# A change to a kernel

A Trainium2 kernel in raw Bass. Each change is traced through the code before it is run; then its result is given, and at the end why.

## The inputs

From the reference program:

~~~python
kernel_name = 'mk_gnn_preln_d4_gnn_r32_9e9c52'
~~~

The reference program's inputs, by name, type and shape:

~~~text
x: float32 [3125, 32]
src: int32 [103125]
dst: int32 [103125]
edge_attr_2: float32 [103125, 2]
edge_attr_3: float32 [103125, 3]
L0_gnn_w: float32 [4, 32, 32]
L0_gnn_fc_w: float32 [1, 64]
L0_gnn_fc_b: float32 [1]
L0_gnn_bias: float32 [32]
L1_gnn_W1_l: float32 [32, 64]
L1_gnn_b1: float32 [64]
L1_gnn_W1_r: float32 [32, 64]
L1_gnn_W2_l: float32 [64, 32]
L1_gnn_b2: float32 [32]
L1_gnn_W2_r: float32 [64, 32]
L2_gnn_g: float32 [32, 96]
L2_gnn_mu: float32 [3, 2]
L2_gnn_sigma: float32 [3, 2]
L2_gnn_root: float32 [32, 32]
L2_gnn_bias: float32 [32]
L3_gnn_stn1_w: float32 [125, 1, 64]
L3_gnn_stn1_b: float32 [64]
L3_gnn_stn2_w: float32 [125, 64, 64]
L3_gnn_stn2_b: float32 [64]
L3_gnn_stn3_w: float32 [64, 64]
L3_gnn_stn3_b: float32 [64]
L3_gnn_stn4_w: float32 [64, 3]
L3_gnn_stn4_b: float32 [3]
L3_gnn_conv_w: float32 [125, 32, 32]
L3_gnn_conv_b: float32 [32]
~~~

## The kernel

This version passes the check below. Parts that the changes do not touch are left out, as marked.

~~~python
from contextlib import ExitStack
import concourse.bass as bass
from concourse import mybir
F32 = mybir.dt.float32
I32 = mybir.dt.int32
BF16 = mybir.dt.bfloat16
ALU = mybir.AluOpType
ACT = mybir.ActivationFunctionType
AX = mybir.AxisListType
P = 128
N = 3125
E = 103125
NB = -(-N // P)
NP = NB * P
NH = NB + 1
HB = 13
STEPS = E // (HB * P) + 1
# ... lines 18 to 21 left out
TB = 32
GROUP = 16
HI = NB * 8
WIDE = NP // 4
# ... lines 26 to 30 left out
        self.name, self.chunk, self.words, self.blocks = name, chunk, words, blocks
        self.block_tiles = block_tiles
        self.pairs, self.odd = divmod(blocks, 2)
        self.turns = (self.pairs + self.odd, self.pairs)
# ... lines 35 to 46 left out
    def step(self, ins):
        ins.then_inc(self.sem, 1)
        self.n += 1
        self.eng.wait_ge(self.sem, self.n)
# ... lines 51 to 77 left out
def stage_setup(nc, g, ins):
    R = g.R
    with ExitStack() as c:
        sb = lambda name, shape, dt: c.enter_context(nc.sbuf_tensor(name, shape, dt))
# ... lines 82 to 98 left out
        copied = sem("su_copied")
# ... lines 100 to 162 left out
def stage_histogram(nc, g):
    keys = ("src",)
    k, two = g.R.key, range(2)
    with ExitStack() as c:
        sb = lambda name, shape, dt: c.enter_context(nc.sbuf_tensor(name, shape, dt))
# ... lines 168 to 175 left out
        with nc.Block() as block:
# ... lines 177 to 184 left out
            def _(dve):
# ... lines 186 to 193 left out
                def half(step, slot):
                    cols = bass.ds(step * HB, HB)
# ... lines 196 to 217 left out
        sb = lambda name, shape, dt: c.enter_context(nc.sbuf_tensor(f"{name}_{o.name}", shape, dt))
# ... lines 219 to 265 left out
def stage_sort(nc, g, o):
    W = o.words
    A = W - 1
    with ExitStack() as c:
        sb = lambda name, shape, dt: c.enter_context(nc.sbuf_tensor(f"so_{o.name}_{name}", shape, dt))
        ps = lambda name, shape: c.enter_context(nc.psum_tensor(f"so_{o.name}_{name}", shape, F32))
# ... lines 272 to 301 left out
        with nc.Block() as block:
# ... lines 303 to 322 left out
            def _(dve):
                ch = Chain(dve, steps)
                def digits(step, b, turn, first):
                    cols = bass.ds(step * HB, HB)
# ... lines 327 to 341 left out
                def places(step, b, turn, first):
                    cols = bass.ds(step * HB, HB)
# ... lines 344 to 432 left out
def stage_spread(nc, g, name, rows, width, marks, to, scattered=None, by_word=False):
    o = g.R
    per = o.chunks // P
    with ExitStack() as c:
        sb = lambda nm, shape: c.enter_context(nc.sbuf_tensor(f"{name}_{nm}", shape, F32))
        ps = lambda nm, shape: c.enter_context(nc.psum_tensor(f"{name}_{nm}", shape, F32))
        keep, marked = sb("keep", [P, per]), sb("marked", [P, per, width])
        if by_word:
            words = sb("spread", [P, width, per])
            spread, to_v, from_v = words.rearrange("p w f -> p f w"), to.rearrange("w (p f) -> p w f", p=P), words[:]
        else:
            spread = sb("spread", [P, per, width])
            to_v, from_v = to.rearrange("(p f) w -> p (f w)", p=P), spread[:].rearrange("p f w -> p (f w)")
        whole, ends, goes_on = sb("whole", [P, 1]), sb("ends", [P, width]), sb("goes_on", [P, width])
        goes_on_t, held_t, before = sb("goes_on_t", [width, P]), sb("held_t", [width, P + 1]), sb("before", [P, width])
# ... lines 448 to 451 left out
        loaded, steps, parts, turned, held, back, spreads, stored = (
# ... lines 453 to 492 left out
def collect_rows(pool, o, sums, to, got, blocks=range(NB)):
# ... lines 494 to 497 left out
def stage_collect(nc, g, name, o, sums, to, ahead=None):
# ... lines 499 to 507 left out
def stage_dense(nc, g, name, src, k, width, dst, weight_parts, collect=None):
    per = P // k
# ... lines 510 to 513 left out
    blocks = lambda q: min(per, NB - q * per)
    with ExitStack() as c:
        sb = lambda nm, shape, dt=F32: c.enter_context(nc.sbuf_tensor(f"{name}_{nm}", shape, dt))
        sem = lambda nm: new_sem(nc, c, f"{name}_{nm}")
        wide = sb("wide", [per * k, per * width])
        cols = sb("cols", [per * k, groups, P])
        ps_t = [c.enter_context(nc.psum_tensor(f"{name}_ps_t{i}", [per * k, wave, P], F32)) for i in range(RING)]
        ps_o = [c.enter_context(nc.psum_tensor(f"{name}_ps_o{i}", [P, wave, per * width], F32)) for i in range(RING)]
        zeroed, loaded, turned, copied, done, taken = (
            sem(n) for n in ("zeroed", "loaded", "turned", "copied", "done", "taken"))
        with nc.Block() as block:
# ... lines 525 to 553 left out
            def _(pe):
# ... lines 555 to 573 left out
                pe.wait_ge(loaded, 16 * per * len(weight_parts))
# ... lines 575 to 579 left out
            def _(act):
                for n, qs in enumerate(waves):
# ... lines 582 to 588 left out
                    last.then_inc(copied, 1)
# ... lines 590 to 604 left out
        sb = lambda nm, shape: c.enter_context(nc.sbuf_tensor(f"{name}_{nm}", shape, F32))
# ... lines 606 to 609 left out
def stage_attention_inputs(nc, g, ins):
    with ExitStack() as c:
        sb = lambda name, shape, dt=F32: c.enter_context(nc.sbuf_tensor(name, shape, dt))
# ... lines 613 to 618 left out
        with nc.Block() as block:
# ... lines 620 to 623 left out
            def _(sp):
                sp.dma_start(w[:], ins["L0_gnn_w"].rearrange("h f o -> f h o")).then_inc(loaded, 16)
                sp.dma_start(fc[:], ins["L0_gnn_fc_w"].to_broadcast([F, 2 * F])).then_inc(loaded, 16)
                sp.dma_start(g.fc_b[:], ins["L0_gnn_fc_b"].rearrange("(a b) -> a b", a=1).to_broadcast([P, 1])).then_inc(loaded, 16)
# ... lines 628 to 638 left out
def stage_attention_tables(nc, g, ins):
    with ExitStack() as c:
        sb = lambda name, shape, dt=F32: c.enter_context(nc.sbuf_tensor(name, shape, dt))
# ... lines 642 to 644 left out
        steps, made, stored = sem("a1_steps"), sem("a1_made"), sem("a1_stored")
        with nc.Block() as block:
            @block.sync
            def _(sp):
                sp.wait_ge(made, 1)
# ... lines 650 to 652 left out
            def _(dve):
# ... lines 654 to 659 left out
                dve.sem_inc(made, 1)
def stage_attention_spline(nc, g, weights, sums64):
    o = g.R
    C8, S, V = o.per_tile, o.chunk, o.vb
    W, parts = 4 * (F + 1), V // P
    with ExitStack() as c:
        sb = lambda name, shape, dt=F32: c.enter_context(nc.sbuf_tensor(f"at_{name}", shape, dt))
# ... lines 667 to 670 left out
        near = [sb(f"near{b}", [P, C8]) for b in two]
# ... lines 672 to 677 left out
        spread = sb("spread", [P, TB, 4, C8])
        sums = sb("sums", [F + 1, 4, TB, C8])
        keep, upto = ([sb(f"{n}{b}", [4, V]) for b in two] for n in ("keep", "upto"))
        pair = [sb(f"pair{b}", [4, 2, V]) for b in two]
        line, fade = ([p[:, k, :] for p in pair] for k in two)
        both = sb("both", [F + 1, 4, 2, V])
        factor, decay = both[:, :, 0, :], both[:, :, 1, :]
        run = [sb(f"run{b}", [F + 1, 4, V]) for b in two]
        rows = [sb(f"rows{b}", [P, parts, W]) for b in two]
        bank = [c.enter_context(nc.psum_tensor(f"at_bank{k}", [P, 512], F32)) for k in range(8)]
# ... lines 688 to 696 left out
        factors_in, differences, exps, made, scanned, rows_turned, rows_copied, seen = (
            sem(n) for n in ("factors_in", "differences", "exps", "made", "scanned", "rows_turned", "rows_copied", "seen"))
        steps, taken, terms = sem("steps"), sem("taken"), sem("terms")
        turned, shifts, probs, turned_back, spreads, summed, copied = (
            sem(n) for n in ("turned", "shifts", "probs", "turned_back", "spreads", "summed", "copied"))
        rec_v = o.rec.rearrange("(p t) w -> p t w", p=P)
        sl = Spline(nc, c, g, "p_2", 64, 64, sums64, shared=(rec, far, F + 5, far_in, 16 * TB))
        outer_view = lambda k: bank[k][0:sl.K, :].rearrange("k (t f c) -> k t f c", f=sl.fin, c=sl.CR)
        sl.ps_outer = [[outer_view(2 * q + r) for r in two] for q in range(3)]
        sl.ps_out = bank[7][:, 0:V]
        sl.ps_by_chunk = bank[7][:, V:V + parts * sl.fout].rearrange("p (q o) -> p q o", o=sl.fout)
        lead, rest = range(2), range(2, sl.XS)
        with nc.Block() as block:
            @block.sync
            def _(sp):
                def load_rec(n, b):
                    sp.dma_start(rec[b][:], rec_v[:, bass.ds(n * TB, TB), :]).then_inc(rec_in[b], 16)
                def load_near(n, b):
                    sp.dma_start(near[b][:], g.near_rows[bass.ds(n * P, P), :]).then_inc(near_in[b], 16)
# ... lines 716 to 724 left out
                def factors(n, b, turn):
                    cols = bass.ds(n * V, V)
                    sp.wait_ge(top_out[b], turn * 16 + 32)
                    sp.dma_start(line[b].rearrange("h (t c) -> h t c", c=C8),
                                 g.top[bass.ds(n * P, P), :].rearrange("(t h) c -> h t c", h=4)).then_inc(line_in[b], 16)
                    sp.dma_start(keep[b][:], o.keep[cols].rearrange("(a v) -> a v", a=1).to_broadcast([4, V])).then_inc(line_in[b], 16)
                    sp.wait_ge(made, n + 1)
                    sp.dma_start(g.factor[:, :, cols], pair[b][:]).then_inc(factors_out[b], 16)
                    sp.wait_ge(factors_out[b], turn * 16 + 16)
                    sp.dma_start(both[:], g.factor[:, :, cols].unsqueeze(0).to_broadcast([F + 1, 4, 2, V])).then_inc(factors_in, 16)
# ... lines 735 to 743 left out
            def _(pool):
                def gather(i, b, reused=True):
# ... lines 746 to 750 left out
                    for t in range(TB):
                        pool.indirect_dma_start(out=far[b][:, t, :], out_offset=None, in_=g.att_table[:, :],
                                                in_offset=bass.IndirectOffsetOnAxis(ap=rec[b][:, t, 0:1], axis=0)).then_inc(far_in[b], 16)
# ... lines 754 to 761 left out
            def _(pe):
# ... lines 763 to 767 left out
                def turn_rows(n, b):
                    pe.wait_ge(scanned, n + 1)
# ... lines 770 to 776 left out
                def one(n, b, first=False):
# ... lines 778 to 788 left out
                    pe.wait_ge(copied, n + 1)
# ... lines 790 to 808 left out
            def _(dve):
                dve.sem_inc(shifts, 1)
                ch = Chain(dve, steps)
                def join(n, b, first):
                    dve.wait_ge(factors_in, n * 16 + 16)
                    dve.wait_ge(copied, n + 2)
# ... lines 815 to 823 left out
                    dve.sem_inc(scanned, 1)
                def factors(n, b, turn):
# ... lines 826 to 833 left out
                    nc.vector.tensor_mul(fade[b], fade[b], keep[b][:]).then_inc(made, 1)
# ... lines 835 to 837 left out
                def one(n, b, turn, first=False, second=False):
# ... lines 839 to 845 left out
                    nc.vector.tensor_sub(shifted[:], leaky[:], top[b][:].unsqueeze(2).to_broadcast([P, C8, S])).then_inc(shifts, 1)
# ... lines 847 to 850 left out
                    nc.vector.tensor_mul(spread[:], ps_prob.unsqueeze(3).to_broadcast([P, TB, 4, C8]),
                                         o.mask[:].unsqueeze(1).unsqueeze(1).to_broadcast([P, TB, 4, C8])).then_inc(spreads, 1)
# ... lines 853 to 869 left out
            def _(act):
                sl.begin_scalar(act)
                act.sem_inc(copied, 1)
# ... lines 873 to 877 left out
                def store_rows(n, b, turn):
                    act.wait_ge(rows_turned, n + 2)
                    act.wait_ge(rows_out[b], turn * 16 + 16)
                    nc.scalar.copy(rows[b][:], ps_rows).then_inc(rows_copied, 1)
                    act.wait_ge(rows_copied, n + 2)
                    act.dma_start(g.att_sums[bass.ds(n * V, V), :].rearrange("(q p) w -> p q w", p=P), rows[b][:]).then_inc(rows_out[b], 16)
                def one(n, b, turn, first=False):
                    act.wait_ge(far_in[b], turn * (16 * TB) + 16 * TB)
                    act.wait_ge(turned, n + 1)
                    nc.scalar.copy(term[:], far[b][:, :, F + 1:F + 5]).then_inc(terms, 1)
# ... lines 888 to 890 left out
                    act.dma_start(g.top[bass.ds(n * P, P), :], top[b][:]).then_inc(top_out[b], 16)
                    act.wait_ge(summed, n + 2)
                    if not first:
                        act.wait_ge(scanned, n)
# ... lines 895 to 897 left out
                    last.then_inc(copied, 1)
# ... lines 899 to 913 left out
                store_rows(o.blocks - 1, (o.blocks - 1) % 2, (o.blocks - 1) // 2)
                sl.store_rows(act, o.blocks - 1)
                sl.end_scalar(act)
                for b in two:
                    act.wait_ge(rows_out[b], 16 * o.turns[b] + 16)
                    act.wait_ge(top_out[b], 16 * o.turns[b] + 16)
def stage_attention_mean(nc, g, got, normed):
    with ExitStack() as c:
        weight = c.enter_context(nc.sbuf_tensor("am_weight", [P, NB, 4], F32))
        steps = new_sem(nc, c, "am_steps")
        with nc.Block() as block:
            @block.vector
            def _(dve):
# ... lines 927 to 930 left out
                ch.step(nc.vector.scalar_tensor_tensor(weight[:], g.degree[g.R.key][:, 0:NB].unsqueeze(2).to_broadcast([P, NB, 4]), 1.0,
                                                       weight[:], ALU.min, ALU.mult))
                ch.step(nc.vector.tensor_mul(normed[:].rearrange("p b (h f) -> p b h f", f=F), v[:, :, :, 0:F],
                                             weight[:].unsqueeze(3).to_broadcast([P, NB, 4, F])))
class Spline:
    def __init__(self, nc, c, g, name, fin, fout, sums, near=None, shared=None):
        o = g.R
        self.nc, self.g, self.o, self.fin, self.fout, self.sums = nc, g, o, fin, fout, sums
        self.near, self.shared = near, shared
        self.C8, self.V = o.per_tile, o.vb
        self.G = P // fout if fin > 1 else 1
        self.RG = 2 if shared is not None else 1
# ... lines 943 to 953 stand in the diff
        sb = lambda nm, shape, dt=F32: c.enter_context(nc.sbuf_tensor(f"{name}_{nm}", shape, dt))
        sem = lambda nm: new_sem(nc, c, f"{name}_{nm}")
        K, J, C8, V = self.K, self.J, self.C8, self.V
        self.w = sb("w", [K, J, fout])
        if shared is None:
            self.rec = [sb(f"rec{b}", [P, TB, o.words], I32) for b in range(self.bufs)]
            self.far, self.col = [sb(f"far{b}", [P, TB, width]) for b in range(self.bufs)], 0
            self.loaded, self.loads = [sem(f"loaded{b}") for b in range(self.bufs)], 16 * (1 + (near is not None))
# ... lines 962 to 968 stand in the diff
        self.basis = [sb(f"basis{k}", [P, self.HT, K]) for k in range(2)]
        self.third = sb("third", [P, TB, 5]) if fin == 1 else None
# ... lines 971 to 978 stand in the diff
            self.gathered = [rows_sem(nc, f"{name}_gathered{b}") for b in range(self.bufs)]
        self.const, self.keep_in, self.out = sem("const"), sem("keep_in"), sem("out")
        self.shifts, self.positions, self.bases, self.spreads = sem("shifts"), sem("positions"), sem("bases"), sem("spreads")
        self.products, self.outers, self.made, self.scanned = sem("products"), sem("outers"), sem("made"), sem("scanned")
        self.turned, self.copied, self.seen = sem("turned"), sem("copied"), sem("seen")
        self.rec_v = o.rec.rearrange("(p t) w -> p t w", p=P)
        self.keep_v = o.keep.rearrange("(a v) -> a v", a=1)
    def banks(self, c, name):
        ps = lambda nm, shape: c.enter_context(self.nc.psum_tensor(f"{name}_{nm}", shape, F32))
        if self.fin > 1:
            self.ps_outer = [[ps(f"ps_outer{k}{r}", [self.K, self.BT, self.fin, self.CR]) for r in range(self.RG)] for k in range(3)]
        else:
# ... lines 991 to 997 stand in the diff
    def begin_sync(self, sp, weights):
        sp.dma_start(self.w[:], weights).then_inc(self.const, 16)
    def load(self, sp, m, b):
        sp.dma_start(self.rec[b][:], self.rec_v[:, bass.ds(m * TB, TB), :]).then_inc(self.loaded[b], 16)
        if self.near is not None:
            sp.dma_start(self.shift[b][:], self.near[bass.ds(m * self.V, self.V), :].rearrange("(t c) d -> c t d", c=self.C8)).then_inc(self.loaded[b], 16)
    def begin_vector(self, dve, ch):
        nc = self.nc
        ends = 3.0e38
        for k, (lo, hi) in enumerate(((ends, 0.0), (-ends, 0.0), (0.0, 0.0), (0.0, -ends), (0.0, ends))):
            nc.vector.memset(self.lows[:, k:k + 1], float(k - 1))
            nc.vector.memset(self.highs[:, k:k + 1], float(k + 1))
            nc.vector.memset(self.floor[:, k:k + 1], lo)
            nc.vector.memset(self.roof[:, k:k + 1], hi)
        ch.step(nc.vector.memset(self.carry[:], 0.0))
        ch.step(nc.vector.tensor_copy(self.fold[:], self.g.ident[0:self.M, 0:self.fout]))
        for k in range(1, self.G):
            ch.step(nc.vector.tensor_add(self.fold[:], self.fold[:], self.g.ident[0:self.M, k * self.fout:(k + 1) * self.fout]))
        if self.RG > 1:
            ch.step(nc.vector.tensor_copy(self.mask[:], self.o.mask[:, 0:self.CR]))
            for r in range(1, self.RG):
                ch.step(nc.vector.tensor_add(self.mask[:], self.mask[:], self.o.mask[:, r * self.CR:(r + 1) * self.CR]))
        dve.sem_inc(self.scanned, 1)
        dve.sem_inc(self.positions, 1)
        dve.sem_inc(self.spreads, 1)
    def points(self, dve, ch, m, b, turn, first=False):
        nc, far = self.nc, self.far[b]
        dve.wait_ge(self.loaded[b], turn * self.loads + self.loads)
        pseudo = self.rec[b][:, :, 1:4].bitcast(F32)
        if self.near is not None:
            dve.wait_ge(self.shifts, m + 1)
            dve.wait_ge(self.gathered[b], turn * (16 * TB) + 16 * TB)
            ch.step(nc.vector.tensor_add(self.pos[:], pseudo, far[:, :, self.fin:self.fin + 3]))
            nc.vector.tensor_sub(self.pos[:], self.pos[:], self.ps_shift[:]).then_inc(self.positions, 1)
            dve.wait_ge(self.positions, m + 2)
            ch.step(nc.vector.tensor_scalar(self.pos[:], self.pos[:], 0.0, 1.0, ALU.max, ALU.min))
            ch.step(nc.vector.tensor_scalar(self.pos[:], self.pos[:], 4.0, None, ALU.mult))
        else:
            ch.step(nc.vector.tensor_scalar(self.pos[:], pseudo, 4.0, None, ALU.mult))
            if self.shared is not None:
                dve.sem_inc(self.positions, 1)
        b5, b55, b255 = [P, TB * 3, 5], [P, TB, 5, 5], [P, self.HT, 25, 5]
        wide = lambda ap: ap.unsqueeze(1).to_broadcast(b5)
        x = self.pos[:].rearrange("p t d -> p (t d)").unsqueeze(2).to_broadcast(b5)
        up, down = self.up, self.down
        ch.put(nc.vector.tensor_sub(up[:], x, wide(self.lows[:])))
        ch.step(nc.vector.tensor_sub(down[:], wide(self.highs[:]), x))
        ch.put(nc.vector.tensor_tensor(up[:], up[:], wide(self.floor[:]), ALU.max))
        ch.step(nc.vector.tensor_tensor(down[:], down[:], wide(self.roof[:]), ALU.max))
        ch.step(nc.vector.tensor_tensor(up[:], up[:], down[:], ALU.min))
        v = up[:].rearrange("p (t d) k -> p t d k", d=3)
        if self.fin > 1:
            ch.step(nc.vector.tensor_mul(self.pair[:].rearrange("p t (a b) -> p t a b", a=5),
                                         v[:, :, 0, :].unsqueeze(3).to_broadcast(b55), v[:, :, 1, :].unsqueeze(2).to_broadcast(b55)))
        for k in range(2):
            if k == 1 or not first:
                dve.wait_ge(self.products, m * TB + (1 - (1 - k) * self.HT))
            ts = slice(k * self.HT, (k + 1) * self.HT)
            if self.fin > 1:
                nc.vector.tensor_mul(self.basis[k][:].rearrange("p t (a b) -> p t a b", b=5),
                                     self.pair[:, ts, :].unsqueeze(3).to_broadcast(b255),
                                     v[:, ts, 2, :].unsqueeze(2).to_broadcast(b255)).then_inc(self.bases, 1)
            else:
                nc.vector.tensor_mul(self.basis[k][:].rearrange("p t (a b) -> p t a b", a=5),
                                     v[:, ts, 0, :].unsqueeze(3).to_broadcast([P, self.HT, 5, 5]),
                                     v[:, ts, 1, :].unsqueeze(2).to_broadcast([P, self.HT, 5, 5])).then_inc(self.bases, 1)
        if self.fin == 1:
            ch.step(nc.vector.tensor_scalar(far[:, :, 0], self.rec[b][:, :, 0], float(N), None, ALU.is_lt))
            ch.step(nc.vector.tensor_mul(self.third[:], v[:, :, 2, :], far[:].to_broadcast([P, TB, 5])))
    def spread(self, dve, m, b, steps):
        nc = self.nc
        bx = [P, self.XT, self.J, self.CR]
        for s in steps:
            if s >= 2:
                dve.wait_ge(self.products, m * TB + ((s - 1) * self.XT + 1))
# ... lines 1073 to 1086 stand in the diff
        pe.sem_inc(self.made, 1)
        pe.sem_inc(self.turned, 1)
    def near_shifts(self, pe, m, b, turn):
        pe.wait_ge(self.loaded[b], turn * self.loads + self.loads)
        pe.wait_ge(self.positions, m + 1)
        self.nc.tensor.matmul(self.ps_shift[:].rearrange("p t d -> p (t d)"), self.o.mask_t[:],
                              self.shift[b][:].rearrange("c t d -> c (t d)"), start=True, stop=True).then_inc(self.shifts, 1)
    def outer_products(self, pe, m, third=None):
        ring = len(self.ps_outer)
        for t in range(TB):
            if t % self.HT == 0:
                pe.wait_ge(self.bases, m * 2 + (t // self.HT + 1))
            if t % self.XT == 0:
                pe.wait_ge(self.spreads, m * self.XS + (t // self.XT + 2))
            if self.fin == 1 and t == 0:
                pe.wait_ge(self.outers, m + 1)
            if third is not None and t == 2 * self.BT:
                pe.wait_ge(*third)
            basis, rows = self.basis[t // self.HT], self.spread_to[(t // self.XT) % 2]
            for r in range(self.RG):
                part = slice(r * self.KR, (r + 1) * self.KR)
                if self.fin == 1:
                    to = self.ps_outer[t // self.bank][:, t % self.bank, :, :]
                else:
                    q = t // self.BT
                    if t % self.BT == 0 and q >= ring:
                        pe.wait_ge(self.outers, m * self.copies + ((q - ring) * self.RG + r + 2))
                    to = self.ps_outer[q % ring][r][:, t % self.BT, :, :]
# ... lines 1115 to 1134 stand in the diff
            else:
# ... lines 1136 to 1149 stand in the diff
                cols = slice(k * self.bank * self.C8, (k * self.bank + bank.shape[1]) * self.C8)
                last = self.nc.scalar.copy(self.outer[:, :, cols].rearrange("k f (t c) -> k t f c", c=self.C8), bank[:])
            last.then_inc(self.outers, 1)
# ... lines 1153 to 1172 stand in the diff
        sl.banks(c, name)
        steps, taken = new_sem(nc, c, f"{name}_steps"), new_sem(nc, c, f"{name}_taken")
# ... lines 1175 to 1180 stand in the diff
                sl.begin_sync(sp, weights)
                for b in ring:
                    sl.load(sp, b, b)
                with sp.Fori(1, turns) as i:
                    for b in ring:
                        sp.wait_ge(sl.spreads, i * (R * sl.XS) + ((b - R + 1) * sl.XS + 1))
                        sl.load(sp, i * R + b, b)
                for n in range(turns * R, o.blocks):
                    sp.wait_ge(sl.spreads, (n - R + 1) * sl.XS + 1)
                    sl.load(sp, n, n % R)
            @block.gpsimd
            def _(pool):
                def gather(i, b):
                    pool.wait_ge(sl.loaded[b], i * sl.loads + sl.loads)
                    pool.sem_inc(taken, 1)
                    for t in range(TB):
                        pool.indirect_dma_start(out=sl.far[b][:, t, :], out_offset=None, in_=table[:, :],
                                                in_offset=bass.IndirectOffsetOnAxis(ap=sl.rec[b][:, t, 0:1], axis=0)).then_inc(sl.gathered[b], 16)
                with pool.Fori(0, turns) as i:
                    for b in ring:
                        gather(i, b)
                for n in range(turns * R, o.blocks):
                    gather(n // R, n % R)
            @block.vector
            def _(dve):
# ... lines 1206 to 1253 stand in the diff
        sl = Spline(nc, c, g, name, fin, fout, sums)
        sl.banks(c, name)
        steps, near_made = new_sem(nc, c, f"{name}_steps"), new_sem(nc, c, f"{name}_near_made")
        o, two = g.R, range(2)
        first, rest = range(min(2, sl.XS)), range(2, sl.XS)
        with nc.Block() as block:
            @block.gpsimd
            def _(pool):
                pool.wait_ge(near_made, 1)
                scatter_rows(pool, o, g.near, g.near_marks, scattered)
            @block.sync
            def _(sp):
                sl.begin_sync(sp, weights)
# ... lines 1267 to 1271 left out
                with sp.Fori(1, o.pairs) as i:
# ... lines 1273 to 1277 left out
            def _(dve):
                ch = Chain(dve, steps)
                def following(n, b, turn):
                    sl.points(dve, ch, n, b, turn)
                    sl.spread(dve, n, b, first)
                    sl.scan(dve, ch, n - 1)
                    sl.spread(dve, n, b, rest)
                nc.vector.tensor_copy(g.near[:, :, 4], g.node_id[:])
                nc.vector.tensor_scalar(g.near[:, :, 0:4], g.att[:, :, 0:4], g.fc_b[:], None, ALU.add).then_inc(near_made, 1)
# ... lines 1287 to 1317 left out
def stage_adjacency(nc, g, collect):
# ... lines 1319 to 1321 left out
    SET = 4
    sets = GROUP // SET
    cut = 16
    with ExitStack() as c:
        sb = lambda name, shape, dt: c.enter_context(nc.sbuf_tensor(f"ad_{name}", shape, dt))
# ... lines 1327 to 1345 left out
        with nc.Block() as block:
# ... lines 1347 to 1351 left out
            def _(sp):
# ... lines 1353 to 1359 left out
                with sp.Fori(0, groups // 2) as i:
                    for b in two:
# ... lines 1362 to 1364 left out
                        sp.dma_start(g.adjacent[bass.ds(n * P, P), :], by_chunk[b][:].rearrange("p k l -> p (k l)")).then_inc(stored[b], 16)
# ... lines 1366 to 1369 left out
            def _(dve):
# ... lines 1371 to 1379 left out
                def one_hots(n, b):
                    cols = bass.ds(n * GROUP, GROUP)
# ... lines 1382 to 1431 left out
            def _(act):
                def copy_sets(n, b, first=False):
                    if not first:
                        act.wait_ge(turned, n * 2 - 2)
                    for k in range(sets):
                        act.wait_ge(counted, n * sets + (k + 1))
                        cols = slice(k * SET * o.per_tile, (k + 1) * SET * o.per_tile)
                        nc.scalar.copy(counts[b][:, :, cols].rearrange("p k (j c) -> p j k c", c=o.per_tile),
                                       ps_set[k % 2][:, :, 0:HI].rearrange("p j (k c) -> p j k c", c=o.per_tile)).then_inc(taken, 1)
                def evacuate(n, b, turn):
                    act.wait_ge(turned, n * 2 + 2)
                    act.wait_ge(stored[b], turn * 16 + 16)
                    nc.scalar.copy(by_chunk[b][:, cut:NB, :], ps_half[1][:, 0:NB - cut, :]).then_inc(out_high, 1)
# ... lines 1445 to 1460 left out
def stage_neighbours(nc, g, name, table, to, beside=None, degree=None, held=(), collect=None, scatter=None):
# ... lines 1462 to 1465 left out
    W, BANK = 3 * F + 1, 512
# ... lines 1467 to 1470 left out
    with ExitStack() as c:
        sb = lambda nm, shape, dt=F32: c.enter_context(nc.sbuf_tensor(f"{name}_{nm}", shape, dt))
# ... lines 1473 to 1475 left out
        rows = work[:, 0:groups * F].rearrange("p (n f) -> p n f", f=F)
        rest = work[:, groups * F:(groups + most) * F].rearrange("p (n f) -> p n f", f=F)
        sums = work[0:W, :]
        parts = sb("parts", [P, groups, W + 1], BF16)
# ... lines 1480 to 1488 left out
        collected = rows_sem(nc, f"{name}_collected") if collect is not None else None
        with nc.Block() as block:
            @block.gpsimd
            def _(pool):
                for k, (at, end) in enumerate(waves):
                    for n in range(at, end):
                        pool.indirect_dma_start(out=rows[:, n, :], out_offset=None, in_=table[:, :],
                                                in_offset=bass.IndirectOffsetOnAxis(ap=g.chunk_node[:, n:n + 1], axis=0)).then_inc(gathered[k], 16)
# ... lines 1497 to 1509 left out
            def _(dve):
# ... lines 1511 to 1518 left out
                for n, (at, end) in enumerate(waves):
                    here, left = rows[:, at:end, :], rest[:, 0:end - at, :]
                    part = [parts[:, at:end, k * F:(k + 1) * F] for k in range(3)]
# ... lines 1522 to 1530 left out
                for k in range(1, banks, 2):
                    cols = slice(k * BANK, min((k + 1) * BANK, NP))
                    dve.wait_ge(done, k + 1)
                    nc.vector.tensor_copy(sums[:, cols], ps_sum[k][0:W, 0:cols.stop - cols.start]).then_inc(copied_d, 1)
# ... lines 1535 to 1547 left out
            def _(pe):
                wave = 0
                for n in range(groups):
# ... lines 1551 to 1562 left out
                    for k in range(banks):
                        cols = slice(k * BANK, min((k + 1) * BANK, NP))
# ... lines 1565 to 1581 left out
            def _(act):
                if extra:
                    extra.scalar(act)
                for k in range(0, banks, 2):
                    cols = slice(k * BANK, min((k + 1) * BANK, NP))
                    act.wait_ge(done, k + 1)
                    nc.scalar.copy(sums[:, cols], ps_sum[k][0:W, 0:cols.stop - cols.start]).then_inc(copied_a, 1)
class EdgeWeights:
# ... lines 1590 to 1592 left out
        sb = lambda nm, shape, dt=F32: c.enter_context(nc.sbuf_tensor(f"ew_{nm}", shape, dt))
# ... lines 1594 to 1602 left out
        last = (STEPS - 1) * HB
        for _, tile, width, value in self.edges:
            self.nc.vector.memset(tile[:, last * width:], value).then_inc(self.filled, 1)
    def load(self, sp):
        for name, tile, width, _ in self.edges:
            load_edges(sp, tile, self.ins[name], width, self.edges_in)
        sp.wait_ge(self.filled, len(self.edges))
        for name, tile, width, _ in self.edges:
            load_last_edges(sp, tile, self.ins[name], width, self.edges_in)
        for to, view in ((self.mu, self.mu_in), (self.scale, self.sigma_in)):
            sp.dma_start(to[:].rearrange("p k d -> p (k d)"),
                         view.rearrange("k d -> (k d)").unsqueeze(0).to_broadcast([P, 6])).then_inc(self.loaded, 16)
# ... lines 1615 to 1640 left out
def stage_messages(nc, g, name, table, to):
# ... lines 1642 to 1644 left out
    with ExitStack() as c:
        sb = lambda nm, shape, dt=F32: c.enter_context(nc.sbuf_tensor(f"{name}_{nm}", shape, dt))
        ps = lambda nm, shape: c.enter_context(nc.psum_tensor(f"{name}_{nm}", shape, F32))
# ... lines 1648 to 1655 left out
        sums, turned_rows = sb("sums", [P, WIDE]), sb("turned_rows", [P, chunks, P])
# ... lines 1657 to 1659 left out
        iotas, steps, indexed, mixes, ready, summed, all_in, copied, turned, out, stored, taken = (
            sem(n) for n in ("iotas", "steps", "indexed", "mixes", "ready", "summed", "all_in", "copied", "turned", "out", "stored", "taken"))
        with nc.Block() as block:
# ... lines 1663 to 1673 left out
            def _(dve):
# ... lines 1675 to 1681 left out
                def mix(step, b, turn):
                    cols = bass.ds(step * HB, HB)
# ... lines 1684 to 1722 left out
            def _(pe):
# ... lines 1724 to 1737 left out
                for q in range(chunks):
                    cols = min(P, WIDE - q * P)
# ... lines 1740 to 1759 left out
def stage_nodes(nc, g, name, rows, work, stores=(), collect=None, ahead=None):
# ... lines 1761 to 1795 left out
def layers(nc, g, ins, out):
# ... lines 1797 to 1809 left out
    c, sb = scope()
    with c:
        g.near, g.fc_b = sb("l0_near", [P, NB, 5]), sb("l0_fc_b", [P, 1])
# ... lines 1813 to 1828 left out
    with c0:
        g.into = sb0("into", [P, NB, F])
        c, sb = scope()
        with c:
# ... lines 1833 to 1837 left out
            held = HeldCounts(nc, c1, g, "held", range(g.R.tiles // GROUP)[4::5][:14])
# ... lines 1839 to 1897 left out
        c, sb = scope()
# ... lines 1899 to 1927 left out
def build(nc, ins, out):
    g = Shared()
    g.R = Order("r", 16, 4, 37, TB)
    with ExitStack() as c:
        dram = lambda name, shape, dt=F32: nc.dram_tensor(name, shape, dt, kind="Internal").ap()
        sb = lambda name, shape, dt=F32: c.enter_context(nc.sbuf_tensor(name, shape, dt))
# ... lines 1934 to 1945 left out
        V = g.R.chunks
# ... lines 1947 to 1958 left out
        g.R.mask_t = sb("mask_t", [g.R.per_tile, P])
        g.iota_row, g.pidx, g.minus_pidx = sb("iota_row", [P, P]), sb("pidx", [P, 1]), sb("minus_pidx", [P, 1])
        g.ident, g.below, g.before = sb("ident", [P, P]), sb("below", [P, P]), sb("before", [P, P])
# ... lines 1962 to 1972 left out
        with ExitStack() as cs:
            sbs = lambda name, shape, dt=F32: cs.enter_context(nc.sbuf_tensor(name, shape, dt))
            cols = STEPS * HB
# ... lines 1976 to 2009 left out
~~~

## The check

Each version is built for the chip and then run in the instruction-level simulator with its race detector on. The run must end, and the outputs must be finite and agree with the reference within bounds. A version can fail by a data race, a semaphore race, a deadlock, NaN or inf, wrong values, a read of memory that it has not written, or a refusal by the build. The simulator fills memory that was never written with NaN and refuses most reads of bytes that still belong to an earlier tile.

## Change 1, to the kernel above

~~~diff
--- before.py
+++ after.py
@@ -943,11 +943,13 @@
         self.CR, self.KR = self.C8 // self.RG, P // self.RG
         self.M = self.G * fout
         self.K, self.J = (125, fin) if fin > 1 else (25, 5)
-        self.parts = self.V // P
+        self.per = 2 if near is not None else 1
+        self.W = self.per * self.V
+        self.parts = self.W // P
         self.XT = 4 if fin > 1 else TB
         self.XS = TB // self.XT
         self.HT = TB // 2
-        self.bufs = 3 if near is not None else 2
+        self.bufs = 4 if near is not None else 2
         self.BT = 512 // (fin * self.CR) if fin > 1 else 1
         self.copies = TB // self.BT * self.RG
         width = fin + 3 if near is not None else fin
@@ -962,7 +964,7 @@
         else:
             self.rec, self.far, self.col, self.loaded, self.loads = shared
         self.shift = [sb(f"shift{b}", [C8, TB, 3]) for b in range(self.bufs)] if near is not None else []
-        self.keep = sb("keep", [self.M, V])
+        self.keep = sb("keep", [self.M, self.W])
         self.pos = sb("pos", [P, TB, 3])
         self.up, self.down = sb("up", [P, TB * 3, 5]), sb("down", [P, TB * 3, 5])
         self.pair = sb("pair", [P, TB, 25]) if fin > 1 else None
@@ -971,8 +973,8 @@
         self.lows, self.highs, self.floor, self.roof = (sb(n, [P, 5]) for n in ("lows", "highs", "floor", "roof"))
         self.spread_to = [sb(f"spread{k}", [P, self.XT, J, self.CR]) for k in range(2 if fin > 1 else 1)]
         self.mask = sb("mask", [P, self.CR]) if self.RG > 1 else o.mask
-        self.outer = sb("outer", [K, J, V])
-        self.run, self.carry = sb("run", [self.M, V]), sb("carry", [self.M, 1])
+        self.outer = sb("outer", [K, J, self.W])
+        self.run, self.carry = sb("run", [self.M, self.W]), sb("carry", [self.M, 1])
         self.fold = sb("fold", [self.M, fout])
         self.rows = sb("rows", [P, self.parts, fout])
         if near is not None:
@@ -991,7 +993,7 @@
             self.bank = 512 // (self.J * self.C8)
             self.ps_outer = [ps(f"ps_outer{k}", [self.K, min(self.bank, TB - t), self.J, self.C8])
                              for k, t in enumerate(range(0, TB, self.bank))]
-        self.ps_out = ps("ps_out", [self.M, self.V])
+        self.ps_out = ps("ps_out", [self.M, self.W])
         self.ps_by_chunk = ps("ps_by_chunk", [P, self.parts, self.fout])
         if self.near is not None:
             self.ps_shift = ps("ps_shift", [P, TB, 3])
@@ -1073,14 +1075,15 @@
             rows = self.third[:] if self.fin == 1 else self.far[b][:, s * self.XT:(s + 1) * self.XT, self.col:self.col + self.fin]
             nc.vector.tensor_mul(self.spread_to[s % 2][:], rows.unsqueeze(3).to_broadcast(bx),
                                  self.mask[:].unsqueeze(1).unsqueeze(1).to_broadcast(bx)).then_inc(self.spreads, 1)
-    def scan(self, dve, ch, m):
-        nc = self.nc
+    def scan(self, dve, ch, m, width=None):
+        nc, width = self.nc, width or self.W
         dve.wait_ge(self.made, m + 2)
         dve.wait_ge(self.keep_in, m * 16 + 16)
         dve.wait_ge(self.turned, m + 1)
-        nc.vector.tensor_tensor_scan(self.run[:], self.keep[:], self.ps_out[:], self.carry[:], ALU.mult, ALU.add).then_inc(self.scanned, 1)
+        nc.vector.tensor_tensor_scan(self.run[:, 0:width], self.keep[:, 0:width], self.ps_out[:, 0:width], self.carry[:],
+                                     ALU.mult, ALU.add).then_inc(self.scanned, 1)
         dve.wait_ge(self.scanned, m + 2)
-        ch.step(nc.vector.tensor_copy(self.carry[:], self.run[:, self.V - 1:self.V]))
+        ch.step(nc.vector.tensor_copy(self.carry[:], self.run[:, width - 1:width]))
     def begin_tensor(self, pe):
         pe.wait_ge(self.const, 16)
         pe.sem_inc(self.products, 1)
@@ -1115,20 +1118,22 @@
                 last = self.nc.tensor.matmul(to.rearrange("k f c -> k (f c)"), basis[part, t % self.HT, :],
                                              rows[part, t % self.XT, :, :].rearrange("p f c -> p (f c)"), start=True, stop=True)
             last.then_inc(self.products, 1)
-    def through_weights(self, pe, m):
-        pe.wait_ge(self.outers, m + 2 if self.fin == 1 else m * self.copies + (self.copies + 1))
+    def through_weights(self, pe, m, blocks=None):
+        blocks = blocks or self.per
+        width = blocks * self.V
+        pe.wait_ge(self.outers, m + 2 if self.fin == 1 else m * (self.per * self.copies) + (blocks * self.copies + 1))
         pe.wait_ge(self.scanned, m + 1)
         if self.shared is not None:
             pe.wait_ge(self.copied, m + 1)
         for f in range(self.J):
-            to = self.ps_out[f % self.G * self.fout:(f % self.G + 1) * self.fout, :]
-            last = self.nc.tensor.matmul(to, self.w[:, f, :], self.outer[:, f, :], start=(f < self.G), stop=(f >= self.J - self.G))
+            to = self.ps_out[f % self.G * self.fout:(f % self.G + 1) * self.fout, 0:width]
+            last = self.nc.tensor.matmul(to, self.w[:, f, :], self.outer[:, f, 0:width], start=(f < self.G), stop=(f >= self.J - self.G))
         last.then_inc(self.made, 1)
-    def turn(self, pe, m):
+    def turn(self, pe, m, blocks=None):
         pe.wait_ge(self.scanned, m + 2)
         pe.wait_ge(self.copied, m + 1)
         pe.sem_inc(self.seen, 1)
-        for q in range(self.parts):
+        for q in range((blocks or self.per) * self.V // P):
             of = self.run[:, q * P:(q + 1) * P]
             if self.G == 1:
                 last = self.nc.tensor.transpose(self.ps_by_chunk[:, q, :], of, self.g.ident[0:self.fout, 0:self.fout])
@@ -1136,14 +1141,17 @@
                 last = self.nc.tensor.matmul(self.ps_by_chunk[:, q, :], of, self.fold[:], start=True, stop=True)
         last.then_inc(self.turned, 1)
     def load_marks(self, act, m):
-        act.dma_start(self.keep[:], self.keep_v[:, bass.ds(m * self.V, self.V)].to_broadcast([self.M, self.V])).then_inc(self.keep_in, 16)
+        act.dma_start(self.keep[:], self.keep_v[:, bass.ds(m * self.W, self.W)].to_broadcast([self.M, self.W])).then_inc(self.keep_in, 16)
     def begin_scalar(self, act):
         self.load_marks(act, 0)
         act.sem_inc(self.outers, 1)
         act.sem_inc(self.copied, 1)
         act.sem_inc(self.out, 16)
-    def copy_products(self, act, m):
-        act.wait_ge(self.made, m + 1)
+    def copy_products(self, act, m, part=0, pair=None):
+        if self.per == 1:
+            act.wait_ge(self.made, m + 1)
+        elif part == 0:
+            act.wait_ge(self.made, pair + 1)
         if self.fin == 1:
             act.wait_ge(self.products, m * TB + (TB + 1))
             for k, bank in enumerate(self.ps_outer):
@@ -1153,20 +1161,23 @@
             return
         for q in range(TB // self.BT):
             act.wait_ge(self.products, m * TB + (q * self.BT + self.BT + 1))
-            cols = slice(q * self.BT * self.C8, (q + 1) * self.BT * self.C8)
+            cols = slice(part * self.V + q * self.BT * self.C8, part * self.V + (q + 1) * self.BT * self.C8)
             to = self.outer[:, :, cols].rearrange("k f (t r c) -> k t f r c", r=self.RG, c=self.CR)
             for r in range(self.RG):
                 self.nc.scalar.copy(to[:, :, :, r, :], self.ps_outer[q % len(self.ps_outer)][r][:]).then_inc(self.outers, 1)
-    def store_rows(self, act, m):
+    def store_rows(self, act, m, blocks=None):
+        parts = (blocks or self.per) * self.V // P
         act.wait_ge(self.turned, m + 2)
         act.wait_ge(self.out, m * 16 + 16)
-        self.nc.scalar.copy(self.rows[:], self.ps_by_chunk[:]).then_inc(self.copied, 1)
+        self.nc.scalar.copy(self.rows[:, 0:parts, :], self.ps_by_chunk[:, 0:parts, :]).then_inc(self.copied, 1)
         act.wait_ge(self.copied, m + 2)
-        act.dma_start(self.sums[bass.ds(m * self.V, self.V), :].rearrange("(q p) w -> p q w", p=P), self.rows[:]).then_inc(self.out, 16)
-        self.load_marks(act, m + 1)
+        act.dma_start(self.sums[bass.ds(m * self.W, parts * P), :].rearrange("(q p) w -> p q w", p=P), self.rows[:, 0:parts, :]).then_inc(self.out, 16)
+        if blocks is None:
+            self.load_marks(act, m + 1)
     def end_scalar(self, act):
-        act.wait_ge(self.out, 16 * self.o.blocks + 16)
-        act.wait_ge(self.keep_in, 16 * self.o.blocks + 16)
+        stores = -(-self.o.blocks // self.per)
+        act.wait_ge(self.out, 16 * stores + 16)
+        act.wait_ge(self.keep_in, 16 * stores + (16 if self.per == 1 else 0))
 def stage_spline_gathered(nc, g, name, weights, fin, fout, sums, table, near):
     with ExitStack() as c:
         sl = Spline(nc, c, g, name, fin, fout, sums, near=near)
@@ -1175,6 +1186,7 @@
         o, ring = g.R, range(sl.bufs)
         R = sl.bufs
         turns, rest = divmod(o.blocks, R)
+        assert rest == 1 and R % 2 == 0
         with nc.Block() as block:
             @block.sync
             def _(sp):
@@ -1206,48 +1218,47 @@
                 ch = Chain(dve, steps)
                 first, rest_of = range(2), range(2, sl.XS)
                 sl.begin_vector(dve, ch)
+                def following(n, b, turn, pair=None):
+                    sl.points(dve, ch, n, b, turn)
+                    sl.spread(dve, n, b, first)
+                    if pair is not None:
+                        sl.scan(dve, ch, pair)
+                    sl.spread(dve, n, b, rest_of)
                 sl.points(dve, ch, 0, 0, 0, first=True)
                 sl.spread(dve, 0, 0, range(sl.XS))
-                sl.points(dve, ch, 1, 1, 0)
-                sl.spread(dve, 1, 1, first)
-                sl.scan(dve, ch, 0)
-                sl.spread(dve, 1, 1, rest_of)
-                def following(n, b, turn):
-                    sl.points(dve, ch, n, b, turn)
-                    sl.spread(dve, n, b, first)
-                    sl.scan(dve, ch, n - 1)
-                    sl.spread(dve, n, b, rest_of)
-                following(2, 2, 0)
+                following(1, 1, 0)
+                following(2, 2, 0, 0)
+                following(3, 3, 0)
                 with dve.Fori(1, turns) as i:
                     ch.restart()
                     for b in ring:
-                        following(i * R + b, b, i)
+                        following(i * R + b, b, i, i * (R // 2) + (b // 2 - 1) if b % 2 == 0 else None)
                 ch.restart()
-                for n in range(turns * R, o.blocks):
-                    following(n, n % R, n // R)
-                sl.scan(dve, ch, o.blocks - 1)
+                following(o.blocks - 1, 0, turns, o.blocks // 2 - 1)
+                sl.scan(dve, ch, o.blocks // 2, sl.V)
             @block.tensor
             def _(pe):
                 sl.begin_tensor(pe)
                 sl.near_shifts(pe, 0, 0, 0)
-                def step(n, nxt, turn):
-                    sl.outer_products(pe, n)
-                    if nxt is not None:
-                        sl.near_shifts(pe, n + 1, nxt, turn)
-                    sl.through_weights(pe, n)
-                    sl.turn(pe, n)
-                step(0, 1, 0)
-                with pe.Fori(0, turns - 1) as i:
+                with pe.Fori(0, turns) as i:
                     for b in ring:
-                        step(i * R + (b + 1), (b + 2) % R, i + (b + 2) // R)
-                for n in range((turns - 1) * R + 1, o.blocks):
-                    step(n, (n + 1) % R if n + 1 < o.blocks else None, (n + 1) // R)
+                        sl.outer_products(pe, i * R + b)
+                        sl.near_shifts(pe, i * R + (b + 1), (b + 1) % R, i + (b + 1) // R)
+                        if b % 2 == 1:
+                            sl.through_weights(pe, i * (R // 2) + b // 2)
+                            sl.turn(pe, i * (R // 2) + b // 2)
+                sl.outer_products(pe, o.blocks - 1)
+                sl.through_weights(pe, o.blocks // 2, blocks=1)
+                sl.turn(pe, o.blocks // 2, blocks=1)
             @block.scalar
             def _(act):
                 sl.begin_scalar(act)
-                with act.Fori(0, o.blocks) as n:
-                    sl.copy_products(act, n)
-                    sl.store_rows(act, n)
+                with act.Fori(0, o.blocks // 2) as u:
+                    for part in range(2):
+                        sl.copy_products(act, u * 2 + part, part, u)
+                    sl.store_rows(act, u)
+                sl.copy_products(act, o.blocks - 1, 0, o.blocks // 2)
+                sl.store_rows(act, o.blocks // 2, blocks=1)
                 sl.end_scalar(act)
 def stage_spline_ones(nc, g, name, weights, fin, fout, sums, scattered):
     with ExitStack() as c:
~~~

### Trace

1. The hunks in order.
 - `__init__`: adds `per` (2 when `near` is given, else 1), `W = per*V`, `parts = W//P`; `bufs` goes from 3 to 4.
 - `keep`, `outer`, `run`, `rows`: free size follows `W`.
 - `banks`: `ps_out` is `[M, W]`, `ps_by_chunk` has `W//P` parts.
 - `scan`: takes `width`; touches `run`, `keep`, `ps_out`, `carry`.
 - `through_weights`, `turn`: take `blocks`; the threshold on `outers` changes.
 - `load_marks`: slices of `W`.
 - `copy_products`: takes `part` and `pair`; the `made` wait becomes conditional; the columns are shifted.
 - `store_rows`, `end_scalar`: partial stores, new totals of `out` and `keep_in`.
 - `stage_spline_gathered`: an assert, DVE scanning per pair, PE running weights and turn after odd blocks only, ACT looping over pairs.

2. Constants. `Order("r", 16, 4, 37, TB)` gives 37 blocks. The chunk of 16 gives 8 chunks per tile, so `V` = 32*8 = 256 and `W` = 512 for the gathered stage. `divmod(37, 4)` = (9, 1) with `R` = 4, so the assert holds. For the ones and the attention splines `near` is None, so `W = V` and the formulas reduce to the old ones: `m*copies + (copies + 1)`, and `16*37 + 16` for both final waits.

3. PSUM shapes. `ps_out` is 512 fp32 = 2 KiB, one bank, and a matmul of 512 columns stays within the one-bank limit that the Trainium skill's PSUM page gives. The bank count remains three for `ps_outer`, one for `ps_out`, then `ps_by_chunk` and `ps_shift`. SBUF: `outer` doubles, and a fourth `rec`/`far`/`shift` set is added; the widths at the call and the other resident tensors are in lines left out, so the total cannot be formed.

4. Does `load_marks` run past `keep`? The last call is `load_marks(18)` from `store_rows(act, 17)`: columns 9216 to 9728. Chunks are 37*256 = 9472. The earlier version's final call, `load_marks(37)`, covered 9472 to 9728, so `keep` has at least 9728 entries; the end is identical. The last scan uses `keep[:, 0:256]` only, columns 9216 to 9472. Marks loads are m = 0..18, 19 of them: `16*19 + 0` matches `end_scalar`. Stores: 19 plus the initial 16 give `16*19 + 16`. The last store covers rows 9216 to 9472. All agree.

5. Can the DVE and PE wait on each other? PE: outer(0), shifts(1), outer(1), shifts(2), weights(0), turn(0). `near_shifts(2)` needs `positions` >= 3, given by begin, points(0), points(1). DVE `following(2, 2, 0, 0)` runs points(2), which needs `shifts` >= 3, met by then, and `products` up to 65, met after outer(1). Then scan(0) needs `made` >= 2, from weights(0), which needs `outers` >= 2*copies + 1 from ACT. ACT copies block 0 and block 1 after `made` >= 1, given by `begin_tensor`. turn(0) needs `scanned` >= 2, from scan(0). No cycle. Last: weights(18) waits `18*(2*copies) + copies + 1`, exactly 37 blocks of copies plus the initial one; scan(18) waits `made` >= 20, and 1 + 19 arrive. Final shifts: i=8, b=3 gives block 36, buffer 0, turn 9, matching the load of block 36.

6. Is `outer` overwritten while PE reads it? ACT waits `made >= pair + 1` at part 0, so weights(pair-1) has completed; part 1 writes columns 256 to 511 of the same free buffer. weights(pair) waits for both halves. This closes.

7. `run`, `ps_out`, `ps_by_chunk`. weights(m) waits `scanned >= m+1`, so scan(m-1) has read `ps_out`. scan(m) waits `turned >= m+1`, so turn(m-1) has read `run`. turn(m) waits `copied >= m+1`, so `rows` copy m-1 has read `ps_by_chunk`. All three remain ordered per pair.

8. Which wait left with the removed per-block `through_weights`? Formerly PE ran outer(n), shifts(n+1), weights(n), turn(n), then outer(n+1). weights(n) waited for all copies of block n on `outers`, so the three `ps_outer` banks were empty at the start of outer(n+1). Now the body is `sl.outer_products(pe, i * R + b)`, `sl.near_shifts(...)`, and weights only under `if b % 2 == 1`. Between block 0 and block 1 there is no weights call.

9. Is there another wait inside `outer_products`? The bank guard reads `if t % self.BT == 0 and q >= ring: pe.wait_ge(self.outers, m * self.copies + ((q - ring) * self.RG + r + 2))`. With `ring` = 3, q = 0, 1, 2 of each block have no `outers` wait. By formula with fin 32 as an example: BT = 2, 16 values of q per block. Block 0, q = 15 writes bank 0 after waiting for the copy of q = 12. The copies of q = 13, 14, 15 (banks 1, 2, 0) are unwaited. Block 1, q = 0 then writes bank 0, which ACT must still read for q = 15 of block 0. Other fin values only change which bank holds which q; the last three copies stay unwaited.

10. Could the order arrive through another engine? PE at t = 0 of block 1 waits for `bases` >= 3 and `spreads` >= XS + 2; both come from DVE. DVE in points(1) waits on `loaded`, `shifts`, `gathered` and `products` (17, then 33); spread waits on `products`. `products` is PE's own count. `following(1, 1, 0)` has pair None, so no scan and no `made` wait. The gather waits on `loaded`, and loads wait on `spreads`. `near_shifts(1)` waits `loaded` and `positions`. None of these carries ACT's `outers`. The `third` argument is not passed here.

11. So the chain is: the last matmul of block 0 increments `products` to 33; this releases ACT's copy of the last bank and, separately, DVE's second basis half and first spread, which release PE's write of bank 0. ACT's read and PE's write of one bank are unordered. The Trainium skill's PSUM page says a TensorE write and a ScalarE read on one bank and quadrant at once raise `PSUM_COLLISION`, with no arbitration. The crossing recurs at every even-to-odd block, 18 times. Odd to even remains covered by weights(pair), which waits for both blocks' copies.

12. Weighing: counts, bounds and liveness agree. The missing order on `ps_outer` between the blocks of a pair is present on every schedule, whether or not ACT happens to finish in time, and it is met at block 1. With a race detector on, the forecast is a data race on the `ps_outer` banks; SBUF space, which cannot be summed, is the lesser risk.

Verdict before the run: it fails with a data race (chance of passing: 5 in 100).

### Result

The version failed with a data race.

~~~text
PsumBankConflict: PSUM bank conflict (core 0): PE WRITE(p_3_ps_outer00) and the earlier Activation READ(p_3_ps_outer00) both use PSUM bank 0, partitions 0-31, and nothing orders them: the earlier instruction is Activation instruction #2417 and engine PE is only synchronized with Activation instructions through #2414.
Prior Instruction I-12016 : ACT TensorCopy wait:S[p_3_products]>=R[Activation_tmp_12013] out=[dt.float32@p_3_outer_set+240:[[16384, 125], [8, 2], [512, 32], [1, 8]]] in=[dt.float32@p_3_ps_outer00_set:[[512, 125], [1, 512]]]  update:S[p_3_outers]++1
Current Instruction I-11409 :  PE Matmult wait:S[p_3_spreads]>=R[PE_tmp_11406] out=[dt.float32@p_3_ps_outer00_set:[[512, 125], [1, 256]]] in=[dt.float32@p_3_spread0_set:[[1024, 128], [1, 256]], dt.float32@p_3_basis0_set:[[2000, 128], [1, 125]]] start_tensor_calc=True stop_tensor_calc=True tile_size=(128, 128) tile_position=(0, 0)  update:S[p_3_products]++1
~~~

## Trying a fix

Steps 9 and 11 found it: PE's write of `p_3_ps_outer00` meets Activation's #2417 copy, ordered only through #2414. The 256-column matmul confirms `BT` = 2. Odd blocks need the previous block's copies waited for; the gathered loop supplies this without touching the other splines.

~~~diff
--- before.py
+++ after.py
@@ -1243,4 +1243,6 @@
                 with pe.Fori(0, turns) as i:
                     for b in ring:
+                        if b % 2 == 1:
+                            pe.wait_ge(sl.outers, (i * R + b) * sl.copies + 1)
                         sl.outer_products(pe, i * R + b)
                         sl.near_shifts(pe, i * R + (b + 1), (b + 1) % R, i + (b + 1) // R)
~~~

`outers` starts at 1 and gains `copies` per block, so before odd block m the new wait covers every copy of block m-1. Even blocks stay covered by `through_weights`. No deadlock follows: those copies need products already issued, `made` from the preceding pair and, ahead of them on ACT, what that pair's `store_rows` waits for, none of which lies behind the wait. The remaining risk is a later fault at the loop tail or in left-out lines, hidden until now by the early stop; the counts there agree, so a pass is likely. Chance of passing: 88 in 100.

The patched version passed the check.

The run confirms that the patched version is free of the race and that no later fault in the check lay behind it; it was not run on a chip. The patch cures the fault. With `BT` = 2, the block's first write goes to bank 0, which the previous block's last copy reads, so waiting for all 16 copies adds no order on the banks beyond what that write needs. The pairing of blocks is kept whole.

## Why change 1 failed

An ACT read and a PE write of one PSUM bank in the same 32-partition quadrant need an order between them; the check's message reports such a pair with none, on bank 0, partitions 0-31. Before the change, `through_weights` ran after every block, and its `outers` wait emptied the banks before the next block's first `outer_products` matmul.

The Trainium skill's PSUM page says that a TensorE write meeting a ScalarE read on one bank and quadrant raises `PSUM_COLLISION`, and readers mostly get wrong data. A run on a chip can therefore go wrong too. DVE work before the write may let the copy finish first, but nothing enforces that (not run).

The trace in hindsight. The forecast was right. Steps 8 to 10 decided it: the removed per-block `outers` wait, the guard that starts at q = 3, and the check that neither `bases` nor `spreads` carries ACT's count. Recounted: `products` reaches 33 after block 0, `spreads` must reach 10, and there are 18 even-to-odd crossings. The example values in step 9 (fin 32, 16 values of q, bank 0) are confirmed by the printed shapes and the +240 offset. Step 1 is wrong in saying that PE runs weights and turn after odd blocks only: the tail also runs both, with `blocks=1`, after block 36, as step 5 counts. Step 9's remark on other fin values is too wide: fin also sets how many values of q a block has, and a fin of 4 would give two, so no last three. Step 2's 8 chunks per tile come from left-out lines of `Order`, but the message's `[1, 8]` and its row of 512 bear them out; step 4's least size of `keep` is inferred from the earlier version's last load, since its allocation is left out. The build refusal over SBUF space left open in step 12 is settled, since the failing version was built and run. The liveness and the tail counts of steps 4 and 5 hold in the patched version, which ran to the end.

To carry over. When a change runs a consumer stage once per pair of blocks instead of once per block, check which waits it carried for a PSUM ring whose own guard skips the first entries of each block, and whether any other semaphore reaching the writer includes the reader's count.
